# Mamba selective-scan block, residual layer norm and top-6 routed experts

A Trainium2 kernel in raw Bass, and a series of changes to it. Each change is traced through the code, then its result is given.

The kernel runs a Mamba block over 8 chunks of 512 tokens, then a routed mixture of 32 experts plus a shared expert. In each chunk 32 steps pipeline the scan: ACT writes decays to da_ps, Pool writes dbu, VE runs tensor_tensor_scan into one of two h slots and multiplies by cb_ps into one of two hc slots, and PE broadcasts C into cb_ps and transposes hc into y_ps. The tables PE_STEPS, ACT_STEPS, VE_STEPS and POOL_STEPS place the projections, convolution, gating, norm and routing between the scan steps, through two PSUM banks px counted by px_full and px_free. The expert phase loads the scattered rows, runs 224 tiles through an eight-step software pipeline, then gathers and weights the results per token. Counting semaphores order everything between engines, and also dependent instructions on one engine.

## The inputs

The reference program's inputs, by name, type and shape:

~~~text
L0_attn_x: float32 [1, 4096, 256]
L0_attn_W_in: float32 [1024, 256]
L0_attn_W_conv: float32 [512, 1, 4]
L0_attn_b_conv: float32 [512]
L0_attn_W_dt: float32 [512, 512]
L0_attn_b_dt: float32 [512]
L0_attn_W_B: float32 [16, 512]
L0_attn_W_C: float32 [16, 512]
L0_attn_A_log: float32 [512, 16]
L0_attn_W_out: float32 [256, 512]
L0_ffn_router_weight: float32 [32, 256]
L0_ffn_e_score_bias: float32 [32]
L0_ffn_gate_up_proj: float32 [32, 256, 256]
L0_ffn_down_proj: float32 [32, 256, 128]
L0_ffn_shared_gate_w: float32 [256, 256]
L0_ffn_shared_up_w: float32 [256, 256]
L0_ffn_shared_down_w: float32 [256, 256]
~~~

## The kernel

This version passes the check below. Parts that the changes do not touch are left out, as marked.

~~~python
from contextlib import ExitStack
import concourse.bass as bass
from concourse import mybir
F32 = mybir.dt.float32
BF16 = mybir.dt.bfloat16
I32 = mybir.dt.int32
U32 = mybir.dt.uint32
ALU = mybir.AluOpType
ACT = mybir.ActivationFunctionType
AX = mybir.AxisListType
P = 128
D = 256
DI = 512
NST = 16
TAPS = 4
L = 4096
CH = 512
NCH = L // CH
KD = D // P
KI = DI // P
TS = CH // P
NT = L // P
E = 32
EI = 128
TOPK = 6
LN_EPS = 1e-5
NEVER, ZAPPED = -3.0e38, -3.2e38
NORM_MIN = 1e-12
CAP = L + P
NTILE = (L * TOPK) // P + E - 1 + 1
BC = 2 * NST
SW = 2 * NST
MH = KI // 2
HD = DI // 2
PE_STEPS = {
    0: [("RX", 0), ("RX", 1)], 1: [("IN", 0), ("IN", 1)], 2: [("IN", 2)], 3: [("IN", 3)],
    4: [("LG", 1), ("Z", 0)], 6: [("Z", 1)], 7: [("Z", 2)], 8: [("Z", 3)],
    9: [("RK", 0)], 10: [("GT", 0), ("GT", 1)],
    11: [("GT", 2), ("GT", 3), ("BC", 0)], 13: [("DT", 0)], 15: [("DT", 1)], 17: [("DT", 2)], 19: [("DT", 3)],
    21: [("OUT", 0)], 23: [("OUT", 1)],
}
LONG = {"BC", "DT"}
AHEAD = {"IN", "BC", "DT"}
BEHIND = {"GT", "OUT"}
LATE = {"RX", "LG", "RK", "PROB", "CHOOSE", "PLACE", "SCATTER"}
ACT_STEPS = {
    1: [("RX", 0), ("RX", 1)], 2: [("IN", 0)], 3: [("IN", 1)], 4: [("IN", 2)], 5: [("IN", 3)],
    6: [("PROB", 0), ("Z", 0)], 7: [("Z", 1)], 8: [("Z", 2)], 9: [("Z", 3), ("TANH", 0)],
    10: [("TANH", 1), ("TANH", 2)], 11: [("TANH", 3), ("GT", 0)], 12: [("GT", 1), ("GT", 2)], 13: [("GT", 3)],
    14: [("BC", 0)], 16: [("DT", 0)], 17: [("ABS", 0)], 18: [("DT", 1), ("EXP", 0)], 19: [("ABS", 1)],
    20: [("DT", 2), ("EXP", 1)], 21: [("ABS", 2)], 22: [("DT", 3), ("EXP", 2)], 23: [("ABS", 3)],
    24: [("EXP", 3)], 25: [("LN", 0)], 26: [("LN", 1)], 27: [("LN", 2)], 28: [("LN", 3)],
}
VE_STEPS = {
    1: [("GATE", 1)], 5: [("LG", 1)],
    6: [("CONV", 0), ("CONV", 1)], 7: [("Z", 0), ("CONV", 2), ("CONV", 3)], 8: [("CHOOSE", 0), ("Z", 1)],
    9: [("Z", 2)], 10: [("PLACE", 0), ("Z", 3)], 11: [("SILU", 0), ("SILU", 1)], 12: [("SILU", 2), ("SILU", 3)],
    15: [("BC", 0)], 17: [("GATE", 0)], 24: [("OUT", 0)], 26: [("OUT", 1), ("STATS", 0)],
    27: [("SOFT", 0)], 28: [("SOFT", 1)], 29: [("SOFT", 2)], 30: [("SOFT", 3), ("NORM", 0)],
}
AFTER = BEHIND | LATE | {"STATS", "NORM", "RSTD"}
POOL_STEPS = {s: [("SCATTER", k) for k in range((s - 11) * TS * TOPK // 21, (s - 10) * TS * TOPK // 21)]
              for s in range(11, SW)}
POOL_STEPS[SW - 3] += [("RSTD", 0)]
AGAIN = 100
MOVED = ("OUT", "STATS", "NORM", "RSTD")
def last_steps(steps, more):
    kept = {s: [u for u in of if u[0] not in MOVED] for s, of in steps.items()}
    return {s: kept.get(s, []) + more.get(s, []) for s in range(SW)}
LAST = {id(steps): last_steps(steps, more) for steps, more in (
# ... lines 71 to 77 left out
AHEAD_TOO = AHEAD | {"TANH", "ABS", "EXP", "LN", "CONV", "SILU", "SOFT"}
BEHIND_TOO = BEHIND | {"STATS", "NORM", "RSTD"}
PROLOGUE = [("IN", m) for m in range(KI)] + [("BC", 0)] + [("DT", m) for m in range(KI)]
EPILOGUE = ([("GT", m) for m in range(KI)] + [("OUT", 0), ("OUT", 1)] + [("RX", 0), ("RX", 1), ("LG", 1), ("RK", 0)]
            + [("TOTAL", 1)])
def bank(use):
    return (use[1] + (use[0] == "DT")) % 2
def tasks(steps, s, ahead, behind, late):
    if not ahead:
        steps = LAST[id(steps)]
    return [u for u in steps.get(s, []) if (ahead or u[0] not in AHEAD_TOO) and (behind or u[0] not in BEHIND_TOO)
            and (late or u[0] not in LATE)]
# ... lines 90 to 105 left out
def use_no(u, c, when):
    b = bank(u)
    if isinstance(c, str) and c == "prologue":
        return [v for v in PROLOGUE if bank(v) == b].index(u)
    if isinstance(c, str) and c == "epilogue":
        before = px_base(b, NCH - 1) + len(body_uses(b, (False, True, True)))
        return before + [v for v in EPILOGUE if bank(v) == b].index(u)
    return px_base(b, c) + body_uses(b, when).index(u)
# ... lines 114 to 119 left out
def wait(eng, sem, value):
    if isinstance(value, int) and value <= 0:
        return
    eng.wait_ge(sem, value)
# ... lines 124 to 131 left out
class AfterScan:
    def __init__(self, nc, ctx, A):
        def sb(name, shape, dt=F32):
            return ctx.enter_context(nc.sbuf_tensor(name, shape, dt))
        def sem(name):
            return ctx.enter_context(nc.semaphore(name))
# ... lines 138 to 165 left out
        self.px = ctx.enter_context(nc.psum_tensor("px", [P, 2, CH], F32))
        self.x1_d = nc.dram_tensor("x1_rows", (L, D), F32, kind="Internal").ap()
        self.rows_d = nc.dram_tensor("expert_rows", (E * CAP, D), F32, kind="Internal").ap()
# ... lines 169 to 241 left out
    def scalar_task(self, act, u, q, i):
# ... lines 243 to 251 left out
        dst = self.gT[:, m, :] if kind == "GT" else self.x1T[:, m, :]
        act.activation(dst, self.px[:, b, :], ACT.Copy).then_inc(self.px_free[b], 1)
    def pool_task(self, pool, u, q, qpar):
        kind, m = u
        m = m % AGAIN
        if kind == "RSTD":
            pool.wait_ge(self.var_done, q + 1)
            pool.tensor_tensor(self.rstd[:], self.var[:], self.half_c[:], ALU.pow).then_inc(self.rstd_done, 1)
        else:
            if m == 0:
                pool.wait_ge(self.rows_ready, q + 1)
                pool.sem_inc(self.seen, 1)
            t, k = m // TOPK, m % TOPK
            pool.indirect_dma_start(self.rows_d, bass.IndirectOffsetOnAxis(self.rows_at[:, qpar, t, k:k + 1], 0),
                                    self.x1[:, qpar, t, :], None).then_inc(self.scattered[qpar], 16)
    ROUTE_STEPS = 15
    def vector_task(self, ve, u, q, qpar, i):
        kind, m = u
        m = m % AGAIN
        b = bank(u)
        x1, xr, mv, stats = self.x1, self.xr, self.mv, self.stats
        here = bass.ds(q * TS, TS)
# ... lines 274 to 276 left out
        def then(ins):
            self.n += 1
            ins.then_inc(self.route, 1)
            ve.wait_ge(self.route, self.ROUTE_STEPS * q + self.n)
            ve.sem_inc(self.seen, 1)
        def rows(a):
            return a.unsqueeze(2).to_broadcast([P, TS, E])
        def cols(a):
            return a.unsqueeze(1).to_broadcast([P, TS, E])
        if kind == "OUT":
# ... lines 287 to 289 left out
            ve.tensor_tensor(r, self.px[:, b, :].rearrange("p (t d) -> p t d", t=2), r,
                             ALU.add).then_inc(self.px_free[b], 1)
        elif kind == "STATS":
            for v in (0, 1):
                ve.wait_ge(self.px_free[bank(("OUT", v))], i[v] + 1)
            for t in range(TS):
                ve.bn_stats(stats[:, t, :], xr[:, t, :]).then_inc(self.ln_step, 1)
# ... lines 297 to 300 left out
            ve.wait_ge(self.ln_step, 2 * TS * (q + 1))
            ve.tensor_scalar(self.var[:], mv[:, :, 1], LN_EPS, None, ALU.add).then_inc(self.var_done, 1)
        elif kind == "NORM":
            ve.wait_ge(self.rstd_done, q + 1)
            if not (isinstance(q, int) and q < 2):
                ve.wait_ge(self.x1_stored, 16 * (q - 1))
                ve.wait_ge(self.scattered[qpar], (q - qpar) * (8 * TS * TOPK))
            for t in range(TS):
                ve.tensor_scalar(x1[:, qpar, t, :], xr[:, t, :], mv[:, t, 0:1], self.rstd[:, t:t + 1],
                                 ALU.subtract, ALU.mult).then_inc(self.x1_done, 1)
        elif kind == "LG":
            self.n = 0
            ve.wait_ge(self.px_full[b], i + 1)
            then(ve.tensor_reduce(rs[:], px3, AX.X, ALU.max))
            ins = ve.tensor_tensor(prob, px3, rows(rs[:]), ALU.subtract)
            ins.then_inc(self.px_free[b], 1)
            ve.wait_ge(self.px_free[b], i + 1)
            ve.sem_inc(self.logits_read, 1)
        elif kind == "CHOOSE":
# ... lines 320 to 330 left out
                last = ve.match_replace(self.zap[:, t, :], top[:, t, :], self.corr[:, t, :], ZAPPED)
            then(last)
            ve.tensor_tensor(self.mask[:, here, :], zap, slots, ALU.not_equal).then_inc(self.mask_done, 1)
        elif kind == "PLACE":
            rank, mask = self.rank[:, here, :], self.mask[:, here, :]
            ve.wait_ge(self.px_full[b], i + 1)
            ve.tensor_copy(rank, px3).then_inc(self.px_free[b], 1)
            then(ve.tensor_tensor(zap, px3, cols(self.region[:]), ALU.add))
            then(ve.tensor_tensor(slots, zap, mask, ALU.mult))
            for t in range(TS):
                last = ve.max(top[:, t, :], self.corr[:, t, 0:E])
            then(last)
            if not (isinstance(q, int) and q < 2):
                ve.wait_ge(self.scattered[qpar], (q - qpar) * (8 * TS * TOPK))
            then(ve.tensor_scalar(self.rows_at[:, qpar], top[:, :, 0:TOPK], -1.0, None, ALU.add))
            then(ve.tensor_reduce(self.msum[:], mask.rearrange("p t e -> p e t"), AX.X, ALU.add))
# ... lines 347 to 357 left out
def mamba(nc, A, after):
    with ExitStack() as ctx:
        def sb(name, shape, dt=F32):
            return ctx.enter_context(nc.sbuf_tensor(name, shape, dt))
        def sem(name):
            return ctx.enter_context(nc.semaphore(name))
# ... lines 364 to 390 left out
        b_dram = nc.dram_tensor("b_rows", (2, NST, CH), F32, kind="Internal").ap()
        carry = sb("carry", [P, NST, KI])
        y_ps = ctx.enter_context(nc.psum_tensor("y_ps", [P, TS, HD], F32))
        da_ps = ctx.enter_context(nc.psum_tensor("da_ps", [P, 2, CH], F32))
        cb_ps = ctx.enter_context(nc.psum_tensor("cb_ps", [P, 2, CH], F32))
# ... lines 396 to 422 left out
        NW = 10
# ... lines 424 to 455 left out
            def body(c, par):
                if not (isinstance(c, int) and c < 2):
                    after.store_rows(sp, c - 2, par)
                if not (isinstance(c, int) and c == 0):
                    load_rows(c - 1)
                if not (isinstance(c, int) and c + 2 >= NCH):
                    load_xT(c + 2, par)
                spread_rows(c + 1, 1 - par)
# ... lines 464 to 476 left out
        def _(pe):
# ... lines 478 to 500 left out
            def spread_c(c, s, par):
                n = s % NST
                if s == 0:
                    pe.wait_ge(bc_step, 3 * (c + 1))
                wait(pe, hc_done, SW * c + s - 1)
                pe.matmul(cb_ps[:, s % 2, :], sel[:, NST + n:NST + n + 1].to_broadcast([3 * BC, P]), bc3[:, par, :],
                          start=True, stop=True).then_inc(cb_full, 1)
            def sum_states(c, s):
                pe.wait_ge(hc_done, SW * c + s + 1)
                if s % NST == 0:
                    wait(pe, g_done, TS * (2 * c + s // NST))
                for t in range(TS):
                    for m in range(MH):
                        mm = pe.matmul(y_ps[:, t, m * P:(m + 1) * P], hc[:, s % 2, m, t * P:(t + 1) * P],
                                       ident[:], is_transpose=True, start=(s % NST == 0 and m == 0 and t % 2 == 0),
                                       stop=(s % NST == NST - 1 and m == MH - 1 and t % 2 == 1), skip_group_check=True)
                mm.then_inc(ytr_done, 1)
            pe.wait_ge(s_w, 16 * NW)
            pe.wait_ge(prepv, 3)
            for u in PROLOGUE:
                part(u, 0, KI if u[0] in LONG else KD, 0, 0, use_no(u, "prologue", None))
            spread_c(0, 0, 0)
            def body(c, par, when):
                ahead, behind, late = when
                for s in range(SW):
                    if s + 1 < SW:
                        spread_c(c, s + 1, par)
                    elif ahead:
                        spread_c(c + 1, 0, 1 - par)
                    if s > 0:
                        sum_states(c, s - 1)
                    elif behind:
                        sum_states(c - 1, SW - 1)
                    for first, at in ((False, s - 1), (True, s)):
                        for u in tasks(PE_STEPS, at, *when):
                            if not first and u[0] not in LONG:
                                continue
                            q, qpar = chunk_of(u, c, par)
                            i = use_no(u, c, when)
                            if u[0] in AFTER:
                                after.tensor_use(pe, u, q, qpar, i, transposes_of(u, c, when))
                            elif u[0] not in LONG:
                                part(u, 0, KD, q, qpar, i)
                            else:
                                part(u, 0 if first else KI // 2, KI // 2 if first else KI, q, qpar, i)
# ... lines 546 to 548 left out
        def _(act):
            def task(u, q, qpar, i, before=None):
                kind, m = u
                b = bank(u)
                if kind in ("IN", "Z", "BC", "DT"):
                    act.wait_ge(px_full[b], i + 1)
                if kind == "IN":
                    if m == 0:
                        act.wait_ge(head_done, q + 1)
                    act.activation(xin[:, m, TAPS - 1:], px[:, b, :], ACT.Copy).then_inc(px_free[b], 1)
                elif kind == "TANH":
                    act.wait_ge(conv_step, KI * TAPS * q + KI * (TAPS - 1) + m + 1)
                    if before is not None:
                        act.wait_ge(px_free[bank(("Z", TS - 1))], before + 1)
                    act.activation(scr[:, m, :], u_sb[:, m, :], ACT.Tanh).then_inc(tanh_u, 1)
                elif kind == "BC":
                    wait(act, brow_stored, 16 * q)
                    act.activation(brow[:], px[0:NST, b, :], ACT.Copy).then_inc(brow_done, 1)
                    act.activation(bc3[:, qpar, :], px[0:3 * BC, b, :], ACT.Copy).then_inc(bc_hi, 1)
                elif kind == "DT":
                    wait(act, dt_done, KI * q)
                    act.activation(vb[:, m, :], px[:, b, :], ACT.Identity, bias=b_dt[:, m:m + 1]).then_inc(px_free[b], 1)
                elif kind == "ABS":
                    act.wait_ge(px_free[bank(("DT", m))], i + 1)
                    act.wait_ge(bc_step, 3 * (q + 1))
                    act.wait_ge(brow_stored, 16 * (q + 1))
                    act.activation(scr[:, m, :], vb[:, m, :], ACT.Abs).then_inc(soft_abs, 1)
                elif kind == "EXP":
                    act.wait_ge(soft_abs, KI * q + m + 1)
                    act.activation(scr[:, m, :], scr[:, m, :], ACT.Exp, scale=-1.0).then_inc(soft_exp, 1)
                elif kind == "LN":
                    act.wait_ge(soft_exp, KI * q + m + 1)
                    act.activation(scr[:, m, :], scr[:, m, :], ACT.Ln, bias=1.0).then_inc(soft_log, 1)
                elif kind == "Z":
                    if m > 0:
                        act.wait_ge(px_free[1 - b], before + 1)
                    act.activation(thz[:], px[:, b, :], ACT.Tanh).then_inc(tanh_z, 1)
            def decay(c, par, s, m):
                n, mt = s % NST, s // NST * MH + m
                if n == 0 and m == 0:
                    act.wait_ge(dt_done, KI * c + mt + MH)
                wait(act, scan_done, (SW * c + s) * MH + m - 1)
                act.activation(da_ps[:, m, :], dt[:, par, mt, :], ACT.Exp,
                               scale=a_neg[:, mt, n:n + 1]).then_inc(da_full, 1)
            def keep_state(c, s):
                n, m0 = s % NST, s // NST * MH
                act.wait_ge(scan_done, (SW * c + s + 1) * MH)
                act.activation(carry[:, n, m0:m0 + MH], h[:, s % 2, :, CH - 1], ACT.Copy).then_inc(carry_done, 1)
            act.wait_ge(s_w, 16 * NW)
            act.activation(a_neg[:], a_neg[:], ACT.Exp).then_inc(prep, 1)
            act.wait_ge(prepv, 4)
            for kind in ("IN", "TANH", "BC", "DT", "ABS", "EXP", "LN"):
                for m in range(1 if kind == "BC" else KI):
                    of = ("DT", m) if kind == "ABS" else (kind, m)
                    task((kind, m), 0, 0, use_no(of, "prologue", None) if of in PROLOGUE else None)
            def body(c, par, when):
                ahead, behind, late = when
                for s in range(SW):
                    decay(c, par, s, 0)
                    if s > 0:
                        keep_state(c, s - 1)
                    elif behind:
                        keep_state(c - 1, SW - 1)
                    decay(c, par, s, 1)
                    for u in tasks(ACT_STEPS, s, *when):
                        q, qpar = chunk_of(u, c, par)
                        of = ("DT", u[1]) if u[0] == "ABS" else u
                        i = use_no(of, c, when) if of[0] in ("IN", "Z", "GT", "BC", "DT", "RX") else None
                        before = use_no(("Z", u[1] - 1), c, when) if u[0] == "Z" and u[1] > 0 else None
                        if u == ("TANH", KI - 1):
                            before = use_no(("Z", TS - 1), c, when)
                        if u[0] in AFTER:
                            after.scalar_task(act, u, q, i)
                        else:
                            task(u, q, qpar, i, before)
            chunks(act, body)
        @block.gpsimd
        def _(pool):
            def times_u(q, qpar, half):
                pool.wait_ge(dt_done, KI * q + MH * (half + 1))
                wait(pool, dbu_done, SW * (q - 1) + NST * (half + 1))
                r = slice(MH * half, MH * (half + 1))
                pool.tensor_tensor(dtu[:, r, :], dt[:, qpar, r, :], u_sb[:, r, :], ALU.mult).then_inc(dtu_done, 1)
            def times_b(c, s):
                n, half = s % NST, s // NST
                if n == 0:
                    pool.wait_ge(dtu_done, 2 * c + half + 1)
                if half == 0:
                    pool.wait_ge(bb_landed[n], 16 * (c + 1))
                wait(pool, scan_done, MH * (SW * c + s - 1))
                pool.tensor_tensor(dbu[:, s % 2], dtu[:, MH * half:MH * (half + 1), :],
                                   bb[:, n, :].unsqueeze(1).to_broadcast([P, MH, CH]), ALU.mult).then_inc(dbu_done, 1)
            times_u(0, 0, 0)
            def body(c, par, when):
                ahead, behind, late = when
                for s in range(SW):
                    times_b(c, s)
                    if s == 1:
                        times_u(c, par, 1)
                    for u in tasks(POOL_STEPS, s, *when):
                        after.pool_task(pool, u, *chunk_of(u, c, par))
                if ahead:
                    times_u(c + 1, 1 - par, 0)
            chunks(pool, body)
        @block.vector
        def _(ve):
            def task(u, q, qpar, i):
                kind, m = u
                b = bank(u)
                if kind == "CONV":
                    conv_tap(q, m, i)
                elif kind == "SILU":
                    ve.wait_ge(tanh_u, KI * q + m + 1)
                    ve.scalar_tensor_tensor(u_sb[:, m, :], scr[:, m, :], 1.0, u_sb[:, m, :],
                                            ALU.add, ALU.mult).then_inc(u_done, 1)
                elif kind == "BC":
                    bc_parts(q, qpar, b, i)
                elif kind == "SOFT":
                    ve.wait_ge(soft_log, KI * q + m + 1)
                    ve.scalar_tensor_tensor(dt[:, qpar, m, :], vb[:, m, :], 0.0, scr[:, m, :],
                                            ALU.max, ALU.add).then_inc(dt_done, 1)
                elif kind == "GATE":
                    ve.wait_ge(ytr_done, SW * q + NST * (m + 1))
                    for t in range(TS):
                        ve.tensor_tensor(g[:, t, m * HD:(m + 1) * HD], y_ps[:, t, :], zg[:, t, m * HD:(m + 1) * HD],
                                         ALU.mult).then_inc(g_done, 1)
                elif kind == "Z":
                    ve.wait_ge(tanh_z, TS * q + m + 1)
                    ve.scalar_tensor_tensor(zg[:, m, :], thz[:], 1.0, px[:, b, :], ALU.add, ALU.mult).then_inc(px_free[b], 1)
            def conv_tap(q, k, i):
                for m in range(KI):
                    src = xin[:, m, k:k + CH]
                    if k == 0:
                        if m == 0:
                            for v in (2, 3):
                                ve.wait_ge(px_free[bank(("IN", v))], i[v - 2] + 1)
                            wait(ve, dtu_done, 2 * q)
                        ve.tensor_scalar(u_sb[:, m, :], src, w_conv[:, m, 0:1], b_conv[:, m:m + 1],
                                         ALU.mult, ALU.add).then_inc(conv_step, 1)
                    else:
                        ve.wait_ge(conv_step, KI * TAPS * q + KI * (k - 1) + m + 1)
                        ve.scalar_tensor_tensor(u_sb[:, m, :], src, w_conv[:, m, k:k + 1], u_sb[:, m, :],
                                                ALU.mult, ALU.add).then_inc(conv_step, 1)
                if k == TAPS - 1:
                    ve.wait_ge(conv_step, KI * TAPS * (q + 1))
                    ve.tensor_copy(xin[:, :, 0:TAPS - 1], xin[:, :, CH:CH + TAPS - 1]).then_inc(head_done, 1)
            def bc_parts(q, par, b, i):
                lo, lo2 = slice(BC, 2 * BC), slice(2 * BC, 3 * BC)
                ve.wait_ge(bc_hi, q + 1)
                for r in (lo, lo2):
                    last = ve.tensor_tensor(bcr[r], px[r, b, :], bc3[r, par, :], ALU.subtract)
                last.then_inc(px_free[b], 1)
                ve.wait_ge(px_free[b], i + 1)
                for r in (lo, lo2):
                    last = ve.tensor_copy(bc3[r, par, :], bcr[r])
                last.then_inc(bc_step, 1)
                ve.wait_ge(bc_step, 3 * q + 1)
                ve.tensor_tensor(bcr[lo2], bcr[lo2], bc3[lo2, par, :], ALU.subtract).then_inc(bc_step, 1)
                ve.wait_ge(bc_step, 3 * q + 2)
                ve.tensor_copy(bc3[lo2, par, :], bcr[lo2]).then_inc(bc_step, 1)
            def scans(c, s):
                n, m0 = s % NST, s // NST * MH
                ve.wait_ge(dbu_done, SW * c + s + 1)
                wait(ve, hc_done, SW * c + s - 1)
                wait(ve, carry_done, SW * c + s - 1)
                for m in range(MH):
                    ve.wait_ge(da_full, MH * (SW * c + s) + m + 1)
                    ve.tensor_tensor_scan(h[:, s % 2, m, :], da_ps[:, m, :], dbu[:, s % 2, m, :],
                                          carry[:, n, m0 + m:m0 + m + 1], ALU.mult, ALU.add).then_inc(scan_done, 1)
            def times_c(c, s):
                ve.wait_ge(cb_full, SW * c + s + 1)
                ve.wait_ge(scan_done, MH * (SW * c + s + 1))
                wait(ve, ytr_done, SW * c + s - 1)
                ve.tensor_tensor(hc[:, s % 2], h[:, s % 2],
                                 cb_ps[:, s % 2, :].unsqueeze(1).to_broadcast([P, MH, CH]),
                                 ALU.mult).then_inc(hc_done, 1)
            ve.memset(xin[:, :, 0:TAPS - 1], 0.0).then_inc(head_done, 1)
            ve.memset(carry[:], 0.0)
            ve.wait_ge(s_w, 16 * NW)
            ve.tensor_copy(sel[:], sel_f[:]).then_inc(prepv, 1)
            ve.tensor_scalar(w_in[:, :, DI:], w_in[:, :, DI:], 0.5, None, ALU.mult).then_inc(prepv, 1)
            ve.tensor_scalar(w_conv[:], w_conv[:], 0.5, None, ALU.mult).then_inc(prepv, 1)
            ve.tensor_scalar(b_conv[:], b_conv[:], 0.5, None, ALU.mult)
            ve.wait_ge(prep, 1)
            ve.tensor_scalar(a_neg[:], a_neg[:], -1.0, None, ALU.mult).then_inc(prepv, 1)
            ve.wait_ge(prepv, 4)
            for kind in ("CONV", "SILU", "BC", "SOFT"):
# ... lines 736 to 740 left out
            def body(c, par, when):
                ahead, behind, late = when
                for s in range(SW):
                    scans(c, s)
                    for u in tasks(VE_STEPS, s, *when):
                        kind, m = u
                        if kind == "GATE" and m == 1:
                            if behind:
                                task(u, c - 1, 1 - par, None)
                            continue
                        q, qpar = chunk_of(u, c, par)
                        i = None
                        if kind == "CONV":
                            i = [use_no(("IN", v), c, when) for v in (2, 3)]
                        elif kind == "STATS":
                            i = [use_no(("OUT", v), c, when) for v in (0, 1)]
                        elif kind in ("OUT", "BC", "LG"):
                            i = use_no(u, c, when)
                        elif kind == "PLACE":
                            i = use_no(("RK", m), c, when)
                        if kind in AFTER:
                            after.vector_task(ve, u, q, qpar, i)
                        else:
                            task(u, q, qpar, i)
                    if s > 0:
                        times_c(c, s - 1)
                    elif behind:
                        times_c(c - 1, SW - 1)
# ... lines 769 to 771 left out
GR = 8
def experts(nc, A, out, after):
    LAG = 3
    HALVES = 2
    with ExitStack() as ctx:
        def sb(name, shape, dt=F32):
            return ctx.enter_context(nc.sbuf_tensor(name, shape, dt))
        def sem(name):
            return ctx.enter_context(nc.semaphore(name))
# ... lines 781 to 803 left out
        YR, XR = 8, 4
# ... lines 805 to 816 left out
        ps = ctx.enter_context(nc.psum_tensor("ps", [P, 6, CH], F32))
# ... lines 818 to 821 left out
        res_d = nc.dram_tensor("results", (NTILE * P, D), F32, kind="Internal").ap()
        tab_d = nc.dram_tensor("tile_table", (2, 2 * P), I32, kind="Internal").ap()
# ... lines 824 to 854 left out
        added = sem("added")
        ln_step = sem("ln2_step")
        var_done = sem("var2_done")
        rstd_done = sem("rstd2_done")
        out_done = sem("out_done")
        s_out = sem("out_written")
        EARLY = NCH // 2
        assert NTILE % 8 == 0
        last_q, last_par = NCH - 1, 1
        def last_use(u):
            return use_no(u, "epilogue", None)
        block = ctx.enter_context(nc.Block())
        def pipeline(eng, step):
            for i in range(8):
                step(i, i)
            with eng.Fori(1, NTILE // 8) as k:
                for r in range(8):
                    step(8 * k + r, r)
            for i in range(NTILE, NTILE + 8):
                step(i, i - NTILE)
        def valid(i, lag):
            return not isinstance(i, int) or (0 <= i - lag < NTILE)
        def load_many(engine, row, most):
            return nc.values_load_multi_w_load_instructions(
                row, engines=[engine], min_val=0, max_val=most,
                skip_runtime_bounds_check_because="the table is worked out from counts and its tiles end at the last")[1]
        NC = 3
        x1_d, rows_d = after.x1_d, after.rows_d
        @block.sync
        def _(sp):
            for dst, src in (
                (tile_no[:], A["tile_no"]),
                (sgu[:], A["sguT"].rearrange("h (k p) n -> p h k n", p=P)),
                (sd[:], A["sdT"].rearrange("h p n -> p h n")),
            ):
                sp.dma_start(dst, src).then_inc(s_c, 16)
            def load_x(c):
                sp.wait_ge(after.x1_stored, 16 * (c + 1))
                sp.dma_start(xall[:, c * TS:(c + 1) * TS, :],
                             x1_d.rearrange("(j p) d -> p j d", p=P)[:, c * TS:(c + 1) * TS, :]).then_inc(s_x[c], 16)
            for c in range(EARLY):
                load_x(c)
            gu_d = A["guT"].rearrange("e (k p) n -> p e k n", p=P)
            d_d = A["dT"].rearrange("e p n -> p e n")
            for e in range(0, E, 4):
                sp.dma_start(wgu[:, e:e + 4], gu_d[:, e:e + 4]).then_inc(s_w, 16)
                sp.dma_start(wd[:, e:e + 4], d_d[:, e:e + 4]).then_inc(s_w, 16)
            after.store_rows(sp, last_q, last_par)
# ... lines 903 to 908 left out
            sp.wait_ge(tab_ready, 1)
            for a in range(2):
                sp.dma_start(tab_d[a].rearrange("(c p) -> p c", p=P), tab_i[:, a, :],
                             allow_slow_non_contiguous=True).then_inc(tab_stored, 16)
            sp.wait_ge(tab_stored, 32)
            sp.dma_start(tab_row[:, :, LAG:], tab_d.unsqueeze(0)).then_inc(tab_back, 16)
            for c in range(EARLY, NCH):
                load_x(c)
            sp.wait_ge(padded, 16 * E)
            sp.wait_ge(tab_back, 16)
            for par in range(2):
                sp.wait_ge(after.scattered[par], 16 * TS * TOPK * NCH // 2)
            first_rows = []
            def step(i, r):
                if r == 0:
                    first_rows[:] = load_many(mybir.EngineType.SP, tab_row[0:1, 1, bass.ds(LAG + i, 8)], E * CAP - P)
                if valid(i, 0):
                    wait(sp, tx_full, i - XR + 1)
                    sp.dma_start(xg[:, r % XR, :], rows_d[bass.ds(first_rows[r], P), :]).then_inc(xg_landed[r % XR], 16)
                if valid(i, 7):
                    sp.wait_ge(y_done, i - 6)
                    sp.dma_start(res_d[bass.ds((i - 7) * P, P), :], yb[:, (r + 1) % YR, :]).then_inc(y_stored[(r + 1) % YR], 16)
            pipeline(sp, step)
            o_d = out.rearrange("(j p) d -> p j d", p=P)
            for j in range(0, NT, GR):
                sp.wait_ge(out_done, j + GR)
                sp.dma_start(o_d[:, j:j + GR, :], xall[:, j:j + GR, :]).then_inc(s_out, 16)
            sp.wait_ge(s_out, 16 * (NT // GR))
        @block.tensor
        def _(pe):
            for u in EPILOGUE:
                after.tensor_use(pe, u, last_q, last_par, last_use(u), transposes_of(u, "epilogue", None))
            for v in (0, 1):
                pe.wait_ge(after.px_free[v], last_use(("TOTAL", 1) if v else ("RK", 0)) + 1)
            pe.wait_ge(s_c, 16 * NC)
            def shared(c):
                pe.wait_ge(s_x[c], 16)
                wait(pe, tr_done, KD * c)
                for k in range(KD):
# ... lines 948 to 971 left out
            def step(i, r):
                if r == 0:
                    experts_of[:] = load_many(mybir.EngineType.PE, tab_row[0:1, 0, bass.ds(i, 8 + LAG)], E - 1)
                if valid(i, 0):
                    pe.wait_ge(xg_landed[r % XR], 16 * (i // XR + 1) if isinstance(i, int) else (i - r % XR) * 4 + 16)
                    wait(pe, xgT_done, i - 1)
                    for k in range(KD):
                        mm = pe.transpose(tx_ps[:, r % 2, k * P:(k + 1) * P], xg[:, r % XR, k * P:(k + 1) * P], ident[:])
                    mm.then_inc(tx_full, 1)
                if valid(i, 1):
                    q = (r + 1) % 2
                    e = experts_of[r + LAG - 1]
                    pe.wait_ge(xgT_done, i)
                    wait(pe, thm_done, i - 2)
                    for k in range(KD):
                        mm = pe.matmul(tg_ps[:, q, :], xgT[:, q, k * P:(k + 1) * P], wgu[:, bass.ds(e, 1), k, :],
                                       start=(k == 0), stop=(k == KD - 1))
                    mm.then_inc(tg_full, 1)
                if valid(i, 2):
                    q = r % 2
                    pe.wait_ge(thm_done, i - 1)
                    wait(pe, hT_done, i - 3)
                    pe.transpose(th_ps[:, q, :], hm2[:, q, :], ident[:]).then_inc(th_full, 1)
                if valid(i, 3):
                    q = (r + 1) % 2
                    e = experts_of[r + LAG - 3]
                    pe.wait_ge(hT_done, i - 2)
                    wait(pe, y_done, i - 4)
                    pe.matmul(td_ps[:, q, :], hT[:, q, :], wd[:, bass.ds(e, 1), :], start=True, stop=True).then_inc(td_full, 1)
# ... lines 1001 to 1005 left out
        def _(act):
# ... lines 1007 to 1020 left out
            for c in range(EARLY):
                shared(c)
            act.wait_ge(dn_full, EARLY)
            def step(i, r):
                if valid(i, 0):
                    act.wait_ge(tx_full, i + 1)
                    wait(act, tg_full, i - 1)
                    act.activation(xgT[:, r % 2, :], tx_ps[:, r % 2, :], ACT.Copy).then_inc(xgT_done, 1)
                if valid(i, 1):
                    q = (r + 1) % 2
                    act.wait_ge(tg_full, i)
                    wait(act, thm_done, i - 2)
                    act.activation(sg2[:, q, :], tg_ps[:, q, 0:EI], ACT.Silu).then_inc(tsg_done, 1)
# ... lines 1034 to 1037 left out
        def _(pool):
            def ln_rstd(g):
                pool.wait_ge(var_done, g + 1)
                pool.tensor_tensor(rstd[:, g * GR:(g + 1) * GR], var[:, g * GR:(g + 1) * GR], half[:, g * GR:(g + 1) * GR],
                                   ALU.pow).then_inc(rstd_done, 1)
            for m in range(TS * TOPK):
                after.pool_task(pool, ("SCATTER", m), last_q - 1, 1 - last_par)
            after.pool_task(pool, ("RSTD", 0), last_q, last_par)
            for m in range(TS * TOPK):
                after.pool_task(pool, ("SCATTER", m), last_q, last_par)
            pool.wait_ge(results_ready, 1)
            pool.wait_ge(weights_done, 1)
            for r in range(YR):
                pool.wait_ge(y_stored[r], 16 * (NTILE // YR))
            for j in range(NT):
                wait(pool, added, TOPK * (j - 1))
                for k in range(TOPK):
                    pool.indirect_dma_start(gb[:, j % 2, k, :], None, res_d,
# ... lines 1056 to 1061 left out
        def _(ve):
            n = [0]
            def then(ins):
                n[0] += 1
                ins.then_inc(step2, 1)
                ve.wait_ge(step2, n[0])
                ve.sem_inc(after.seen, 1)
            def rows(a):
                return a.unsqueeze(2).to_broadcast([P, NT, E])
            def cols(a):
                return a.unsqueeze(1).to_broadcast([P, NT, E])
            ve.memset(zeros[:], 0.0).then_inc(zero_ready, 1)
            ve.memset(onef[:], 1.0)
            ve.memset(tab_row[:, :, 0:LAG], 0)
            for u, of in ((("OUT", 0), ("OUT", 0)), (("OUT", 1), ("OUT", 1)), (("STATS", 0), None), (("NORM", 0), None),
                          (("LG", 1), ("LG", 1)), (("CHOOSE", 0), None), (("PLACE", 0), ("RK", 0))):
                i = [last_use(("OUT", v)) for v in (0, 1)] if u[0] == "STATS" else last_use(of) if of else None
                after.vector_task(ve, u, last_q, last_par, i)
            def product(c):
                for half in range(HALVES):
                    s = HALVES * c + half
# ... lines 1083 to 1085 left out
            def add_shared(c):
                ve.wait_ge(dn_full, c + 1)
                ve.tensor_tensor(xall[:, c * TS:(c + 1) * TS, :], xall[:, c * TS:(c + 1) * TS, :], dn_ps[:],
                                 ALU.add).then_inc(dn_added, 1)
            C, N_, INC, EXC = (cnt[:, i, :] for i in range(4))
# ... lines 1091 to 1111 left out
            then(ve.tensor_copy(tab_i[:, 0, :], tab[:, 2, :]))
            ve.tensor_tensor(tab_i[:, 1, :], tab[:, 4, :], tab[:, 5, :], ALU.add).then_inc(tab_ready, 1)
            for c in range(EARLY):
                product(c)
# ... lines 1116 to 1122 left out
            then(last)
            ve.tensor_scalar(results_at[:], top[:, :, 0:TOPK], -1.0, None, ALU.add).then_inc(results_ready, 1)
            then(ve.tensor_tensor(prob[:], prob[:], mask[:], ALU.mult))
            then(ve.tensor_reduce(rs[:], prob[:], AX.X, ALU.add))
            then(ve.tensor_scalar(rs[:], rs[:], NORM_MIN, None, ALU.max))
            then(ve.reciprocal(rs[:], rs[:]))
            then(ve.tensor_tensor(prob[:], prob[:], rows(rs[:]), ALU.mult))
            for k in range(TOPK):
                then(ve.tensor_tensor(tmp, slots, rows(top[:, :, k]), ALU.is_equal))
                then(ve.tensor_tensor(tmp, tmp, prob[:], ALU.mult))
                then(ve.tensor_reduce(wk[:, :, k], tmp, AX.X, ALU.add))
            ve.memset(half, -0.5)
            ve.sem_inc(weights_done, 1)
            def step(i, r):
                if valid(i, 1):
                    q = (r + 1) % 2
                    ve.wait_ge(tsg_done, i)
                    wait(ve, th_full, i - 2)
                    ve.tensor_tensor(hm2[:, q, :], sg2[:, q, :], tg_ps[:, q, EI:2 * EI], ALU.mult).then_inc(thm_done, 1)
                if valid(i, 2):
                    ve.wait_ge(th_full, i - 1)
                    wait(ve, td_full, i - 3)
                    ve.tensor_copy(hT[:, r % 2, :], th_ps[:, r % 2, :]).then_inc(hT_done, 1)
                if valid(i, 3):
                    q = (r + 1) % 2
                    slot = (r + 5) % YR
                    ve.wait_ge(td_full, i - 2)
                    if not (isinstance(i, int) and i - 3 < YR):
                        ve.wait_ge(y_stored[slot], 16 * ((i - 3) // YR) if isinstance(i, int) else (i - 3 - slot) * 2)
                    ve.tensor_copy(yb[:, slot, :], td_ps[:, q, :]).then_inc(y_done, 1)
            pipeline(ve, step)
            def normalise(g):
                ve.wait_ge(rstd_done, g + 1)
                for j in range(g * GR, (g + 1) * GR):
                    ve.tensor_scalar(xall[:, j, :], xall[:, j, :], mv[:, j, 0:1], rstd[:, j:j + 1],
                                     ALU.subtract, ALU.mult).then_inc(out_done, 1)
            for j in range(NT):
                if j % TS == 0 and j // TS >= EARLY:
                    product(j // TS)
                    add_shared(j // TS)
                if j % TS == 0:
                    ve.wait_ge(dn_added, j // TS + 1)
                ve.wait_ge(gathered[j % 2], 16 * TOPK * (j // 2 + 1))
                for k in range(TOPK):
                    if k > 0:
                        ve.wait_ge(added, TOPK * j + k)
                    ve.scalar_tensor_tensor(xall[:, j, :], gb[:, j % 2, k, :], wk[:, j, k:k + 1], xall[:, j, :],
                                            ALU.mult, ALU.add).then_inc(added, 1)
                ve.wait_ge(added, TOPK * (j + 1))
                ve.bn_stats(stats[:, j, :], xall[:, j, :]).then_inc(ln_step, 1)
                ve.wait_ge(ln_step, 2 * j + 1)
                ve.bn_aggr(mv[:, j, :], stats[:, j, :]).then_inc(ln_step, 1)
                if j % GR == GR - 1:
                    g = slice(j + 1 - GR, j + 1)
                    ve.wait_ge(ln_step, 2 * j + 2)
                    ve.tensor_scalar(var[:, g], mv[:, g, 1], LN_EPS, None, ALU.add).then_inc(var_done, 1)
                if j % GR == 4 and j > GR:
                    normalise(j // GR - 1)
# ... lines 1181 to 1186 left out
def kernel(**inputs):
# ... lines 1188 to 1195 left out
    arrays = {
# ... lines 1197 to 1205 left out
        "ident": np.eye(P, dtype=np.float32), "sel3": np.tile(np.eye(BC, dtype=np.float32), (3, 1)),
# ... lines 1207 to 1209 left out
    A = {k: nc.dram_tensor(k + "_d", v.shape, F32, kind="ExternalInput").ap() for k, v in arrays.items()}
    out = nc.dram_tensor("out_d", (L, D), F32, kind="ExternalOutput").ap()
# ... lines 1212 to 1215 left out
~~~

## The check

Each version is built for the chip and then run in the instruction-level simulator with its race detector on. The run must end, and the outputs must be finite and agree with the reference within bounds. A version can fail by a data race (a PSUM bank conflict among them), a semaphore race, a deadlock, NaN or inf, wrong values, a read of memory that it has not written, or a refusal by the build. The simulator fills memory that was never written with NaN and refuses most reads of bytes that still belong to an earlier tile.

## Change 1, to the kernel above

~~~diff
--- before.py
+++ after.py
@@ -523,14 +523,14 @@
             def body(c, par, when):
                 ahead, behind, late = when
                 for s in range(SW):
+                    if s > 0:
+                        sum_states(c, s - 1)
+                    elif behind:
+                        sum_states(c - 1, SW - 1)
                     if s + 1 < SW:
                         spread_c(c, s + 1, par)
                     elif ahead:
                         spread_c(c + 1, 0, 1 - par)
-                    if s > 0:
-                        sum_states(c, s - 1)
-                    elif behind:
-                        sum_states(c - 1, SW - 1)
                     for first, at in ((False, s - 1), (True, s)):
                         for u in tasks(PE_STEPS, at, *when):
                             if not first and u[0] not in LONG:
@@ -710,7 +710,6 @@
                 n, m0 = s % NST, s // NST * MH
                 ve.wait_ge(dbu_done, SW * c + s + 1)
                 wait(ve, hc_done, SW * c + s - 1)
-                wait(ve, carry_done, SW * c + s - 1)
                 for m in range(MH):
                     ve.wait_ge(da_full, MH * (SW * c + s) + m + 1)
                     ve.tensor_tensor_scan(h[:, s % 2, m, :], da_ps[:, m, :], dbu[:, s % 2, m, :],
@@ -718,7 +717,6 @@
             def times_c(c, s):
                 ve.wait_ge(cb_full, SW * c + s + 1)
                 ve.wait_ge(scan_done, MH * (SW * c + s + 1))
-                wait(ve, ytr_done, SW * c + s - 1)
                 ve.tensor_tensor(hc[:, s % 2], h[:, s % 2],
                                  cb_ps[:, s % 2, :].unsqueeze(1).to_broadcast([P, MH, CH]),
                                  ALU.mult).then_inc(hc_done, 1)
@@ -858,16 +856,16 @@
         rstd_done = sem("rstd2_done")
         out_done = sem("out_done")
         s_out = sem("out_written")
-        EARLY = NCH // 2
+        EARLY = 1
         assert NTILE % 8 == 0
         last_q, last_par = NCH - 1, 1
         def last_use(u):
             return use_no(u, "epilogue", None)
         block = ctx.enter_context(nc.Block())
-        def pipeline(eng, step):
-            for i in range(8):
-                step(i, i)
-            with eng.Fori(1, NTILE // 8) as k:
+        def pipeline(eng, step, peeled=1):
+            for i in range(8 * peeled):
+                step(i, i % 8)
+            with eng.Fori(peeled, NTILE // 8) as k:
                 for r in range(8):
                     step(8 * k + r, r)
             for i in range(NTILE, NTILE + 8):
@@ -1127,12 +1125,17 @@
             then(ve.tensor_scalar(rs[:], rs[:], NORM_MIN, None, ALU.max))
             then(ve.reciprocal(rs[:], rs[:]))
             then(ve.tensor_tensor(prob[:], prob[:], rows(rs[:]), ALU.mult))
-            for k in range(TOPK):
-                then(ve.tensor_tensor(tmp, slots, rows(top[:, :, k]), ALU.is_equal))
-                then(ve.tensor_tensor(tmp, tmp, prob[:], ALU.mult))
-                then(ve.tensor_reduce(wk[:, :, k], tmp, AX.X, ALU.add))
             ve.memset(half, -0.5)
-            ve.sem_inc(weights_done, 1)
+            def weights_in_order(i):
+                k = i // 3
+                if i % 3 == 0:
+                    then(ve.tensor_tensor(tmp, slots, rows(top[:, :, k]), ALU.is_equal))
+                elif i % 3 == 1:
+                    then(ve.tensor_tensor(tmp, tmp, prob[:], ALU.mult))
+                else:
+                    then(ve.tensor_reduce(wk[:, :, k], tmp, AX.X, ALU.add))
+                if i == 3 * TOPK - 1:
+                    ve.sem_inc(weights_done, 1)
             def step(i, r):
                 if valid(i, 1):
                     q = (r + 1) % 2
@@ -1150,16 +1153,19 @@
                     if not (isinstance(i, int) and i - 3 < YR):
                         ve.wait_ge(y_stored[slot], 16 * ((i - 3) // YR) if isinstance(i, int) else (i - 3 - slot) * 2)
                     ve.tensor_copy(yb[:, slot, :], td_ps[:, q, :]).then_inc(y_done, 1)
-            pipeline(ve, step)
+                if isinstance(i, int) and 4 <= i < 4 + 3 * TOPK:
+                    weights_in_order(i - 4)
+            pipeline(ve, step, peeled=3)
             def normalise(g):
                 ve.wait_ge(rstd_done, g + 1)
                 for j in range(g * GR, (g + 1) * GR):
                     ve.tensor_scalar(xall[:, j, :], xall[:, j, :], mv[:, j, 0:1], rstd[:, j:j + 1],
                                      ALU.subtract, ALU.mult).then_inc(out_done, 1)
             for j in range(NT):
-                if j % TS == 0 and j // TS >= EARLY:
-                    product(j // TS)
-                    add_shared(j // TS)
+                if j % TS == 1 and EARLY <= j // TS + 1 < NCH:
+                    product(j // TS + 1)
+                if j % TS == 3 and EARLY <= j // TS + 1 < NCH:
+                    add_shared(j // TS + 1)
                 if j % TS == 0:
                     ve.wait_ge(dn_added, j // TS + 1)
                 ve.wait_ge(gathered[j % 2], 16 * TOPK * (j // 2 + 1))
~~~

The change puts sum_states before spread_c, drops the carry_done wait in scans and the ytr_done wait in times_c, sets EARLY to 1, and spreads the weight computation over peeled pipeline steps. Two things are to be checked: whether cb_full implies that sum_states has read the hc slot times_c overwrites, and whether da_full implies that keep_state is done with the h slot and carry that scans uses.

Write g for SW * c + s. times_c of step g overwrites the hc slot that sum_states of step g - 2 read. At its step g - 1 PE now issues that sum_states, eight transposes, and then spread_c of step g, whose cb_full increment is number g + 1, the count times_c awaits. The Trainium skill's PSUM page says matmuls complete in program order, so the slot has been read. No loop arises: at step k both PE calls wait for hc_done k, and times_c of k - 1 waits on PE only for the spread_c issued at step k - 2, while a GATE ahead of it needs the sum_states issued at step k - 1.

scans of step g writes the h slot that keep_state of g - 2 read, and reads carry written by keep_state of g - SW. ACT issues keep_state of g - 2 in step g - 1, ahead of the first decay of step g, which raises da_full to MH * g + 1. The same page calls ScalarE's queue strict FIFO, so da_full covers both.

The 18 weight operations fall at i = 4 to 21 of 24 peeled steps, and add_shared runs for chunks 1 to 7 at j = 3 to 27.

Verdict: it passes the check.

Result: the version passed the check.

## Change 2, to the kernel above

~~~diff
--- before.py
+++ after.py
@@ -597,10 +597,11 @@
             act.wait_ge(s_w, 16 * NW)
             act.activation(a_neg[:], a_neg[:], ACT.Exp).then_inc(prep, 1)
             act.wait_ge(prepv, 4)
-            for kind in ("IN", "TANH", "BC", "DT", "ABS", "EXP", "LN"):
-                for m in range(1 if kind == "BC" else KI):
-                    of = ("DT", m) if kind == "ABS" else (kind, m)
-                    task((kind, m), 0, 0, use_no(of, "prologue", None) if of in PROLOGUE else None)
+            order = [("IN", m) for m in range(KI)] + [("TANH", m) for m in range(KI)] + [("BC", 0)]
+            order += [(kind, m) for m in range(KI) for kind in ("DT", "ABS", "EXP", "LN")]
+            for kind, m in order:
+                of = ("DT", m) if kind == "ABS" else (kind, m)
+                task((kind, m), 0, 0, use_no(of, "prologue", None) if of in PROLOGUE else None)
             def body(c, par, when):
                 ahead, behind, late = when
                 for s in range(SW):
@@ -710,7 +711,6 @@
                 n, m0 = s % NST, s // NST * MH
                 ve.wait_ge(dbu_done, SW * c + s + 1)
                 wait(ve, hc_done, SW * c + s - 1)
-                wait(ve, carry_done, SW * c + s - 1)
                 for m in range(MH):
                     ve.wait_ge(da_full, MH * (SW * c + s) + m + 1)
                     ve.tensor_tensor_scan(h[:, s % 2, m, :], da_ps[:, m, :], dbu[:, s % 2, m, :],
~~~

The change reorders the scalar engine's prologue so that DT, ABS, EXP and LN run in turn for each m, and removes the carry_done wait from scans. Two things are to be checked: whether every wait in the reordered prologue can be met by work already issued or independent of it, and whether da_full implies that keep_state has read h[:, s % 2] and written carry before scans runs.

At q = 0 the DT task's `wait(act, dt_done, KI * q)` returns at once, leaving px_full. ABS m waits for px_free from DT m, for bc_step 3 and for brow_stored 16. EXP m and LN m wait for m + 1 from the activation just ahead of each. bc_step comes from bc_parts, which needs bc_hi from the BC task queued before DT 0; VE reaches it after SILU, whose TANH tasks are queued earlier too. brow_stored counts the store of brow, which BC fills. DT 1 to DT 3 write only vb and free px, so no wait placed ahead of them needs them. bc_step 3 still puts ABS's write of scr behind SILU's read.

scans of step g = SW * c + s reuses the h slot that keep_state of g - 2 read, and reads the carry that keep_state of g - SW wrote. ACT issues keep_state of g - 2 between the two decays of step g - 1. scans waits for da_full MH * g + 1, the first decay of step g. ScalarE's queue is strict FIFO by the Trainium skill's PSUM page, so both keep_state calls are finished.

Verdict: it passes the check.

Result: the version passed the check.

## Change 3, on top of change 1

~~~diff
--- before.py
+++ after.py
@@ -44,23 +44,23 @@
 BEHIND = {"GT", "OUT"}
 LATE = {"RX", "LG", "RK", "PROB", "CHOOSE", "PLACE", "SCATTER"}
 ACT_STEPS = {
-    1: [("RX", 0), ("RX", 1)], 2: [("IN", 0)], 3: [("IN", 1)], 4: [("IN", 2)], 5: [("IN", 3)],
-    6: [("PROB", 0), ("Z", 0)], 7: [("Z", 1)], 8: [("Z", 2)], 9: [("Z", 3), ("TANH", 0)],
-    10: [("TANH", 1), ("TANH", 2)], 11: [("TANH", 3), ("GT", 0)], 12: [("GT", 1), ("GT", 2)], 13: [("GT", 3)],
-    14: [("BC", 0)], 16: [("DT", 0)], 17: [("ABS", 0)], 18: [("DT", 1), ("EXP", 0)], 19: [("ABS", 1)],
-    20: [("DT", 2), ("EXP", 1)], 21: [("ABS", 2)], 22: [("DT", 3), ("EXP", 2)], 23: [("ABS", 3)],
-    24: [("EXP", 3)], 25: [("LN", 0)], 26: [("LN", 1)], 27: [("LN", 2)], 28: [("LN", 3)],
+    2: [("RX", 0), ("RX", 1)], 3: [("IN", 0)], 4: [("IN", 1)], 5: [("IN", 2)], 6: [("IN", 3)],
+    7: [("Z", 0)], 8: [("PROB", 0), ("Z", 1)], 9: [("Z", 2)], 10: [("Z", 3), ("TANH", 0)],
+    11: [("TANH", 1), ("TANH", 2)], 12: [("TANH", 3), ("GT", 0)], 13: [("GT", 1), ("GT", 2)], 14: [("GT", 3)],
+    15: [("BC", 0)], 17: [("DT", 0)], 18: [("ABS", 0)], 19: [("DT", 1), ("EXP", 0)], 20: [("ABS", 1)],
+    21: [("DT", 2), ("EXP", 1)], 22: [("ABS", 2)], 23: [("DT", 3), ("EXP", 2)], 24: [("ABS", 3)],
+    25: [("EXP", 3)], 26: [("LN", 0), ("LN", 1)], 27: [("LN", 2)], 28: [("LN", 3)],
 }
 VE_STEPS = {
-    1: [("GATE", 1)], 5: [("LG", 1)],
-    6: [("CONV", 0), ("CONV", 1)], 7: [("Z", 0), ("CONV", 2), ("CONV", 3)], 8: [("CHOOSE", 0), ("Z", 1)],
-    9: [("Z", 2)], 10: [("PLACE", 0), ("Z", 3)], 11: [("SILU", 0), ("SILU", 1)], 12: [("SILU", 2), ("SILU", 3)],
-    15: [("BC", 0)], 17: [("GATE", 0)], 24: [("OUT", 0)], 26: [("OUT", 1), ("STATS", 0)],
-    27: [("SOFT", 0)], 28: [("SOFT", 1)], 29: [("SOFT", 2)], 30: [("SOFT", 3), ("NORM", 0)],
+    1: [("GATE", 1)],
+    7: [("LG", 1), ("CONV", 0), ("CONV", 1)], 8: [("Z", 0), ("CONV", 2), ("CONV", 3)], 9: [("CHOOSE", 0), ("Z", 1)],
+    10: [("Z", 2)], 11: [("PLACE", 0), ("Z", 3)], 12: [("SILU", 0), ("SILU", 1)], 13: [("SILU", 2), ("SILU", 3)],
+    16: [("BC", 0)], 18: [("GATE", 0)], 25: [("OUT", 0)], 27: [("OUT", 1), ("STATS", 0)],
+    28: [("SOFT", 0)], 29: [("SOFT", 1), ("SOFT", 2)], 30: [("SOFT", 3), ("NORM", 0)],
 }
 AFTER = BEHIND | LATE | {"STATS", "NORM", "RSTD"}
-POOL_STEPS = {s: [("SCATTER", k) for k in range((s - 11) * TS * TOPK // 21, (s - 10) * TS * TOPK // 21)]
-              for s in range(11, SW)}
+POOL_STEPS = {s: [("SCATTER", k) for k in range((s - 12) * TS * TOPK // 20, (s - 11) * TS * TOPK // 20)]
+              for s in range(12, SW)}
 POOL_STEPS[SW - 3] += [("RSTD", 0)]
 AGAIN = 100
 MOVED = ("OUT", "STATS", "NORM", "RSTD")
@@ -264,7 +264,7 @@
             t, k = m // TOPK, m % TOPK
             pool.indirect_dma_start(self.rows_d, bass.IndirectOffsetOnAxis(self.rows_at[:, qpar, t, k:k + 1], 0),
                                     self.x1[:, qpar, t, :], None).then_inc(self.scattered[qpar], 16)
-    ROUTE_STEPS = 15
+    ROUTE_STEPS = 14
     def vector_task(self, ve, u, q, qpar, i):
         kind, m = u
         m = m % AGAIN
@@ -334,8 +334,10 @@
         elif kind == "PLACE":
             rank, mask = self.rank[:, here, :], self.mask[:, here, :]
             ve.wait_ge(self.px_full[b], i + 1)
-            ve.tensor_copy(rank, px3).then_inc(self.px_free[b], 1)
-            then(ve.tensor_tensor(zap, px3, cols(self.region[:]), ALU.add))
+            ve.tensor_copy(rank, px3)
+            ve.tensor_tensor(zap, px3, cols(self.region[:]), ALU.add).then_inc(self.px_free[b], 1)
+            ve.wait_ge(self.px_free[b], i + 1)
+            ve.sem_inc(self.seen, 1)
             then(ve.tensor_tensor(slots, zap, mask, ALU.mult))
             for t in range(TS):
                 last = ve.max(top[:, t, :], self.corr[:, t, 0:E])
@@ -1039,8 +1041,9 @@
                 pool.tensor_tensor(rstd[:, g * GR:(g + 1) * GR], var[:, g * GR:(g + 1) * GR], half[:, g * GR:(g + 1) * GR],
                                    ALU.pow).then_inc(rstd_done, 1)
             for m in range(TS * TOPK):
+                if m == TS * TOPK // 2 + 1:
+                    after.pool_task(pool, ("RSTD", 0), last_q, last_par)
                 after.pool_task(pool, ("SCATTER", m), last_q - 1, 1 - last_par)
-            after.pool_task(pool, ("RSTD", 0), last_q, last_par)
             for m in range(TS * TOPK):
                 after.pool_task(pool, ("SCATTER", m), last_q, last_par)
             pool.wait_ge(results_ready, 1)
~~~

The change moves most scalar, vector and Pool steps one later, merges a px_free increment and a route step in PLACE with ROUTE_STEPS at 14, and issues the last RSTD among the scatters. Two things are to be checked: whether px_free follows both px3 reads and ROUTE_STEPS equals the route increments per chunk, and whether the shifted tables leave no cycle of waits over the px banks.

PLACE reads px3 in `ve.tensor_copy(rank, px3)` and again in the tensor_tensor that writes zap, and px_free[b] is now raised by the second. VectorE's queue is strict FIFO, so the bank is released after both reads. The wait for px_free i + 1 then orders zap before the multiply into slots. One `then` is gone and ROUTE_STEPS drops from 15 to 14; the other `then` calls of a chunk are untouched.

PE held at its tasks of step p has already issued spread_c of p + 1. VE can therefore finish times_c of p + 1 and reach its tasks of p + 3, and ACT its tasks of p + 4. Every reader that frees a bank for PE step p stands at most at p + 2 on ACT (IN 3 at 6 for LG at 4, DT 3 at 23 for OUT 0 at 21) or p + 1 on VE (PLACE at 11 for GT 0 at 10, BC at 16 for DT 1 at 15). Each px_full reader stands one or more steps after its matmul. The waits form no cycle.

The moved RSTD needs var_done from STATS, which waits on no scatter.

Verdict: it passes the check.

Result: the version passed the check.

## Change 4, on top of change 1

~~~diff
--- before.py
+++ after.py
@@ -709,7 +709,6 @@
             def scans(c, s):
                 n, m0 = s % NST, s // NST * MH
                 ve.wait_ge(dbu_done, SW * c + s + 1)
-                wait(ve, hc_done, SW * c + s - 1)
                 for m in range(MH):
                     ve.wait_ge(da_full, MH * (SW * c + s) + m + 1)
                     ve.tensor_tensor_scan(h[:, s % 2, m, :], da_ps[:, m, :], dbu[:, s % 2, m, :],
@@ -1039,8 +1038,9 @@
                 pool.tensor_tensor(rstd[:, g * GR:(g + 1) * GR], var[:, g * GR:(g + 1) * GR], half[:, g * GR:(g + 1) * GR],
                                    ALU.pow).then_inc(rstd_done, 1)
             for m in range(TS * TOPK):
+                if m == TS * TOPK // 2 + 1:
+                    after.pool_task(pool, ("RSTD", 0), last_q, last_par)
                 after.pool_task(pool, ("SCATTER", m), last_q - 1, 1 - last_par)
-            after.pool_task(pool, ("RSTD", 0), last_q, last_par)
             for m in range(TS * TOPK):
                 after.pool_task(pool, ("SCATTER", m), last_q, last_par)
             pool.wait_ge(results_ready, 1)
~~~

The change removes the hc_done wait from scans, and issues the last chunk's RSTD partway through the preceding chunk's scatters. Two things are to be checked: whether times_c is ordered to finish reading h[:, s % 2] before tensor_tensor_scan overwrites that slot, and whether var_done can reach RSTD's count without the scatters that now follow it.

times_c(0, 0) reads h[:, 0] and is the last instruction of VE's step 1, after both scans of that step. scans(0, 2) follows it directly in the queue and writes h[:, 0]. The waits left before its first scan are dbu_done 3 and da_full 5. Pool's times_b(0, 2) waited for scan_done 2. ACT's first decay of step 2 waited for scan_done 2 * 2 - 1 = 3, which is met by the first scan of step 1, issued before times_c(0, 0). Neither wait depends on hc_done, so the write is ordered only behind work ahead of the read.

The Trainium skill's VectorE page calls the gap between two DVE ops a start-to-start gap and not a data-visibility fence, so queue position does not order them for the check. The damage measured there is for read after write; this pair is write after read, so what is broken here is the check's rule.

RSTD waits for var_done 8 from STATS, and VE's STATS waits on no scatter, so that place holds. The first scan of step 2 writes h without a semaphore behind times_c's read.

Verdict: it fails with a data race.

Result: the version failed with a data race.

~~~text
RaceCondition: Single-core race (core 0)
WRITE(h) without proper synchronization with prior op READ(h) which is DVE instruction #48, but this WRITE is only synchronized with DVE instructions through #46.
Prior Instruction I-7085 : DVE TensorTensor wait:S[scan_done]>=2 out=[dt.float32@hc_set:[[2048, 128], [1, 1024]]] in=[dt.float32@h_set:[[2048, 128], [1, 1024]], dt.float32@cb_ps_set:[[1024, 128], [0, 2], [1, 512]]] op=AluOpType.mult  update:S[hc_done]++1
[cut]
~~~

## Change 5, to the kernel above

~~~diff
--- before.py
+++ after.py
@@ -718,7 +718,6 @@
             def times_c(c, s):
                 ve.wait_ge(cb_full, SW * c + s + 1)
                 ve.wait_ge(scan_done, MH * (SW * c + s + 1))
-                wait(ve, ytr_done, SW * c + s - 1)
                 ve.tensor_tensor(hc[:, s % 2], h[:, s % 2],
                                  cb_ps[:, s % 2, :].unsqueeze(1).to_broadcast([P, MH, CH]),
                                  ALU.mult).then_inc(hc_done, 1)
~~~

The change removes the wait on ytr_done that times_c makes before it writes hc[:, s % 2]. Two things are to be checked: whether the remaining waits in times_c imply that sum_states has read the previous contents of that hc slot, and whether the hc_done wait in spread_c keeps cb_ps[:, s % 2, :] intact until times_c has read it.

times_c(0, 3) writes hc[:, 1], which sum_states(0, 1) reads. PE's body at s = 2 issues spread_c(0, 3) and then sum_states(0, 1), and both wait for hc_done 2. times_c(0, 3) waits for cb_full 4, raised by spread_c(0, 3), the matmul directly in front of those transposes, and for scan_done 8, which VE raises itself. Neither implies that the transposes have run.

The waits ahead of it on VE do not help. scans(0, 4) waits for dbu_done and carry_done, which Pool and ACT pace by scan_done, for VE's own hc_done, and for da_full. ACT's decays of step 4 follow its IN 0 and IN 1 tasks, whose matmuls PE issued in step 1, before sum_states(0, 1).

spread_c of step s overwrites the cb_ps half that times_c of s - 2 read, and `wait(pe, hc_done, SW * c + s - 1)` counts that times_c, so the second place holds. At the first, VE may overwrite hc[:, 1] while PE still transposes the old state, and y_ps would take wrong sums.

Verdict: it fails with a data race.

Result: the version failed with a data race.

~~~text
RaceCondition: Single-core race (core 0)
WRITE(hc) without proper synchronization with prior op READ(hc) which is PE instruction #45, but this WRITE is only synchronized with PE instructions through #44.
Prior Instruction I-473 :  PE Matmult wait:S[hc_done]>=2 out=[dt.float32@y_ps_set:[[1024, 128], [1, 128]]] in=[dt.float32@identity_set:[[128, 128], [1, 128]], dt.float32@hc_set+1024:[[2048, 128], [1, 128]]] start_tensor_calc=False stop_tensor_calc=False is_transpose=True tile_size=(128, 128) tile_position=(0, 0) 
Current Instruction I-7115 : DVE TensorTensor wait:S[scan_done]>=8 out=[dt.float32@hc_set+1024:[[2048, 128], [1, 1024]]] in=[dt.float32@h_set+1024:[[2048, 128], [1, 1024]], dt.float32@cb_ps_set+512:[[1024, 128], [0, 2], [1, 512]]] op=AluOpType.mult  update:S[hc_done]++1
~~~
